# A change to a kernel

A Trainium2 kernel in raw Bass. Each change is traced through the code before it is run; then its result is given, and at the end why.

## The inputs

From the reference program:

~~~python
kernel_name = 'mk_seq_preln_d1_jaxref_r8_90a8a0'
~~~

The reference program's inputs, by name, type and shape:

~~~text
L0_attn_hidden_states: float32 [4, 512, 512]
L0_attn_Wq: float32 [4096, 512]
L0_attn_Wk: float32 [1024, 512]
L0_attn_Wv: float32 [1024, 512]
L0_attn_Wo: float32 [512, 4096]
L0_attn_Wg: float32 [4096, 512]
L0_attn_Win: float32 [32, 512]
L0_attn_dt_bias: float32 [32]
L0_attn_A_log_bias: float32 [32]
L0_attn_gnorm_w: float32 [128]
L0_ffn_W: float32 [512, 512]
L0_ffn_b: float32 [512]
L0_ffn_Wq: float32 [256, 512]
L0_ffn_Wk: float32 [256, 512]
L0_ffn_A: float32 [8, 16, 512]
L0_ffn_Bm: float32 [8, 512, 16]
~~~

## The kernel

This version passes the check below. Parts that the changes do not touch are left out, as marked.

~~~python
from contextlib import ExitStack
import numpy as np
import concourse.bass as bass
from concourse import mybir
ALU = mybir.AluOpType
ACT = mybir.ActivationFunctionType
AX = mybir.AxisListType
F32 = mybir.dt.float32
F32R = mybir.dt.float32r
P = 128
B, L, HID = 4, 512, 512
H, KVH, D = 32, 8, 128
C = 128
BL = 32
TB = C // BL
HG = H // KVH
NC = L // C
KT = HID // P
NT = B * NC
GW = HG * D
# ... lines 21 to 27 stand in the diff
LEAST_DT = 2.0 ** -60
def wait_ge(engine, sem, count):
# ... lines 30 to 40 stand in the diff
    for i, (lhs, rhs) in enumerate(pairs):
        if half and i == len(pairs) // 2:
            wait_ge(pe, *half)
        for j, (a, e) in enumerate(((0, 0), (1, 0), (0, 1))):
            mm = pe.matmul(out, lhs[a], rhs[e], start=(i == 0 and j == 0), stop=(i == len(pairs) - 1 and j == 2))
    return mm
def x_parts(keep, b, kt, t):
    return keep["shared"][:, b * KT + kt, 0, t], keep["shared"][:, b * KT + kt, 1, t]
def project(pe, keep, w, w0, b, into):
    return wide(pe, into[:, :, :].rearrange("p h t -> p (h t)"),
                [((w[0][:, kt, w0:w0 + D], w[1][:, kt, w0:w0 + D]), x_parts(keep, b, kt, slice(0, L))) for kt in range(KT)])
def rotate(dve, keep, bank, s):
    half, x = D // 2, bank[:, :, :].rearrange("p h t -> p (h t)")
    rope_a, rope_b, sin = keep["rope_a"], keep["rope_b"], keep["sin"]
    dve.tensor_tensor(rope_a[:, s, :], x, keep["cos"][:, :], ALU.mult)
    dve.tensor_tensor(rope_b[0:half, s, :], x[half:D, :], sin[0:half, :], ALU.mult)
    dve.tensor_tensor(rope_b[half:D, s, :], x[0:half, :], sin[half:D, :], ALU.mult).then_inc(keep["rope_terms"], 1)
def add_rope(pool, keep, n, b, r):
    s = (b + r) % 2
    pool.wait_ge(keep["rope_terms"], ROPED * n + r + 1)
# ... lines 61 to 68 stand in the diff
            return ctx.enter_context(nc.sbuf_tensor(name, shape, dt))
        def pb(name, shape):
            return ctx.enter_context(nc.psum_tensor(name, shape, F32))
        def sem(name):
            return ctx.enter_context(nc.semaphore(name))
        xin = sb("n_xin", [P, NT, HID])
# ... lines 75 to 79 left out
        xn = sb("n_xn", [P, NORM_SLOTS, HID])
        xt = sb("n_xt", [P, NORM_SLOTS, KT, P])
        win = sb("n_win", [P, KT, H])
# ... lines 83 to 99 stand in the diff
        pre_set, ex_set, u1_set, df_set, rc_set, ln_set, log_set = (sem(f"n_{n}_set") for n in (
            "pre", "ex", "u1", "df", "rc", "ln", "log"))
        gg_set, G_set, wexp_set, eg_set = sem("n_gg_set"), sem("n_G_set"), sem("n_wexp_set"), sem("n_eg_set")
        dt_set, dt_up_set, ln_dt_set, ln_dt_min = sem("n_dt_set"), sem("n_dt_up_set"), sem("n_ln_dt_set"), sem("n_ln_dt_min")
        row_set = [sem(f"n_row_set{k}") for k in range(TAB)]
        tabs_done, tabs_saved, g_out = sem("n_tabs_done"), sem("n_tabs_saved"), sem("n_g_out")
        block = ctx.enter_context(nc.Block())
# ... lines 107 to 140 stand in the diff
                pool.wait_ge(w_hi, j + 1)
                pool.tensor_tensor(dst(w[1], i), part(w_raw, i), dst(w[0], i).bitcast(F32), ALU.subtract).then_inc(w_lo, 1)
            pool.memset(ident[:, :], 0.0).then_inc(const_set, 1)
# ... lines 144 to 148 left out
            for b in range(B):
                c0, c1 = b * NC, (b + 1) * NC
                pool.wait_ge(mv_set, c1)
# ... lines 152 to 167 stand in the diff
            def statistics(b):
# ... lines 169 to 176 left out
            def normalise(i):
# ... lines 178 to 181 left out
                dve.tensor_scalar(xn[:, i % NORM_SLOTS, :], xin[:, i, :], mv[:, i, 0:1], rstd[:, i:i + 1],
                                  ALU.subtract, ALU.mult).then_inc(xn_set, 1)
            def low_part(i):
# ... lines 185 to 195 stand in the diff
                for i in range(b * NC, (b + 1) * NC):
                    if i % NC == 2 and b + 1 < B:
                        statistics(b + 1)
# ... lines 199 to 215 stand in the diff
            dve.wait_ge(df_set, 2)
            dve.wait_ge(log_set, 1)
            dve.tensor_tensor(ln[:, :], ln[:, :], df[:, :], ALU.subtract).then_inc(ln_set, 1)
# ... lines 219 to 225 left out
            for c in range(NC):
                at = slice(c * C, (c + 1) * C)
                scan = dve.tensor_tensor_scan(G[:, at], ones[:, :], gg[:, at], 0.0, ALU.mult, ALU.add)
            scan.then_inc(G_set, 1)
            dve.wait_ge(G_set, 1)
# ... lines 231 to 241 stand in the diff
                act.wait_ge(xt_done, i + 1)
                act.activation(x_part(0, i), pt[i % 2][:, :, :], ACT.Copy)
                if i >= NORM_SLOTS:
                    act.wait_ge(dt_done, i - NORM_SLOTS + 1)
                    act.wait_ge(lo_set, i - NORM_SLOTS + 1)
                act.activation(xt[:, i % NORM_SLOTS, :, :], pt[i % 2][:, :, :], ACT.Copy).then_inc(xt_saved, 1)
# ... lines 248 to 292 stand in the diff
                    pe.wait_ge(xt_saved, i - 1)
                for k in range(KT):
                    t = pe.transpose(pt[i % 2][:, k, :], xn[:, i % NORM_SLOTS, k * P:(k + 1) * P], ident[:, :])
# ... lines 296 to 301 stand in the diff
                                  start=(k == 0), stop=(k == KT - 1))
# ... lines 303 to 333 stand in the diff
        def sb(name, shape, dt=F32):
            return ctx.enter_context(nc.sbuf_tensor(name, shape, dt))
        def pb(name):
# ... lines 337 to 347 stand in the diff
        e_row = sb("e_row", [P, 2, HG, C])
        probs = sb("probs", [P, 2, HG, C])
        q_part = [sb(f"q_{e}", [P, HG, C], F32R) for e in ("hi", "lo")]
        k_part = [sb(f"k_{e}", [P, L], F32R) for e in ("hi", "lo")]
# ... lines 352 to 363 left out
        p_proj = [pb(f"p_proj{i}") for i in range(3)]
        p_y = [pb(f"p_y{i}") for i in range(2)]
        p_score, p_cst = (pb(n) for n in ("p_score", "p_cst"))
        p_tok = keep["p_tok"]
# ... lines 368 to 390 stand in the diff
        def unit(n, at):
            return UNITS * n + (at if ahead(n) else GATE_UNIT.index(at))
        def bank(n, b, at):
            return p_proj[BANKS[at] if ahead(n) else LAST_BANKS[GATE_UNIT.index(at)]]
# ... lines 395 to 403 left out
        def has_last(n):
            return not (isinstance(n, int) and n == 0)
        def more(n, c, by):
# ... lines 407 to 418 stand in the diff
                return table[c, b, bass.ds(g, 1)].rearrange("a h t -> a (h t)").to_broadcast([P, HG * C])
            def load_g(g, b, c):
                sp.dma_start(g_row[:, c % 2].rearrange("p h t -> p (h t)"), rows_of(g_dram, g, b, c)).then_inc(g_in[c % 2], 16)
            def load_e(g, b, c):
# ... lines 423 to 428 stand in the diff
                sp.dma_start(keep["gn"][:, :], io["gnorm_w"].rearrange("(p a) -> p a", a=1)).then_inc(keep["gn_in"], 16)
            def step(g, b, n):
                if not ahead(n):
                    for s in range(2):
                        sp.wait_ge(z_out[s], 16 * TB * (n - 2))
# ... lines 434 to 439 stand in the diff
                        sp.wait_ge(decay_set, m + 1)
# ... lines 441 to 455 left out
                    if not ahead(n):
                        for k in (SLOTS + 2 * c, SLOTS + 2 * c + 1):
# ... lines 458 to 465 stand in the diff
                            load_half("wq_t", g + 1, 2)
# ... lines 467 to 479 left out
        def _(pe):
# ... lines 481 to 488 stand in the diff
            def bank_free(n, b, at):
# ... lines 490 to 506 left out
            def next_unit(g, b, n, at):
                if not ahead(n):
                    return
# ... lines 510 to 532 stand in the diff
                if c == 0:
# ... lines 534 to 536 left out
                at = slice(c * C, (c + 1) * C)
                wide(pe, p_score[:, :, :], [([w[:, at] for w in k_part], [w[:, :, :] for w in q_part])]).then_inc(score_done, 1)
# ... lines 539 to 552 stand in the diff
                pe.wait_ge(probs_set, m + 1)
# ... lines 554 to 578 stand in the diff
                    chunk_state(n, c)
# ... lines 580 to 586 stand in the diff
                gates(g, b, n, 3)
# ... lines 588 to 605 stand in the diff
                    lo = dve.tensor_tensor(dst(wq[1], i), part(w_raw, i), dst(wq[0], i).bitcast(F32), ALU.subtract)
                lo.then_inc(q_split, 1)
# ... lines 608 to 673 left out
            def step(g, b, n):
# ... lines 675 to 683 left out
                rotate_next(g, b, n, K_UNIT, 0)
# ... lines 685 to 691 stand in the diff
                    q_low(n, b, c + 1)
                    make_z(n, c - 1)
                    opening_lows(n, (2 * c, 2 * c + 1))
                    rotate_next(g, b, n, Q_UNIT[c - 1], c)
# ... lines 696 to 703 stand in the diff
                make_z(n, 2)
# ... lines 705 to 716 left out
            make_z(LAST, 3)
# ... lines 718 to 726 stand in the diff
# ... lines 727 to 749 left out
            def squares(n, c):
                act.wait_ge(y_done, NC * n + c + 1)
                wait_ge(act, squares_set, NC * n + c)
                for h in range(HG):
# ... lines 754 to 777 stand in the diff
                    for k in pieces:
                        opening_high(act, keep, k)
            def step(g, b, n):
# ... lines 781 to 784 left out
# ... lines 785 to 791 stand in the diff
                for c in (1, 2):
# ... lines 793 to 800 stand in the diff
                if ahead(n):
# ... lines 802 to 804 left out
# ... lines 805 to 814 stand in the diff
                        act.wait_ge(unit_done, unit(n, Q_UNIT[3]) + 1)
# ... lines 816 to 821 left out
        def _(pool):
# ... lines 823 to 825 left out
            def row_landed(n, c):
                pool.wait_ge(g_in[c % 2], 16 * (2 * n + c // 2 + 1))
# ... lines 828 to 839 stand in the diff
# ... lines 840 to 844 left out
            def first():
# ... lines 846 to 849 left out
# ... lines 850 to 865 stand in the diff
# ... lines 866 to 887 left out
QA = E * DK + E * R // 2
# ... lines 889 to 954 left out
def heads(pe, keep, out, s, j, slot, opening=False, some=range(HP)):
# ... lines 956 to 965 left out
def output_stage(nc, io, keep):
    ident, raw_in, z_out, hi_set, lo_set, heads_done, z_hi, z_lo = (keep[k] for k in (
        "ident", "raw_in", "z_out", "hi_set", "lo_set", "heads_done", "z_hi", "z_lo"))
    tokens = keep["tokens"]
    SCALE = 1.0 / float(np.sqrt(np.float32(DK)))
    with ExitStack() as ctx:
        def sb(name, shape, dt=F32):
            return ctx.enter_context(nc.sbuf_tensor(name, shape, dt))
        def pb(name, shape=(P, HID)):
            return ctx.enter_context(nc.psum_tensor(name, list(shape), F32))
        def sem(name):
            return ctx.enter_context(nc.semaphore(name))
# ... lines 978 to 983 left out
        xt_part = [sb(f"xt_{n}", [P, KT, P], F32R) for n in ("hi", "lo")]
# ... lines 985 to 991 left out
        xn = sb("xn", [P, HID])
# ... lines 993 to 995 left out
        small_in = sem("small_in")
# ... lines 997 to 1000 left out
        xt_done, qk_done, keys_saved, prod_set, sc_set, mx_set, nmx_set, ew_set = (sem(s) for s in (
            "xt_done", "qk_done", "keys_saved", "prod_set", "sc_set", "mx_set", "nmx_set", "ew_set"))
# ... lines 1003 to 1024 left out
        def ahead(i):
            same = [(i + 1, j) for j in range(1, NP)] if has_before(i) and has_ahead(i, 1) else []
            return same + ([(i + 2, 0)] if has_ahead(i, 2) else [])
        @block.sync
        def _(sp):
            def load_x(b, u):
                sp.dma_start(tokens[:, u % 2, :], rows(io["x"], b, u)).then_inc(x_in[u % 2], 16)
# ... lines 1032 to 1250 left out
def build(nc, io):
    with ExitStack() as ctx:
        def sb(stack, name, shape, dt=F32):
# ... lines 1254 to 1259 stand in the diff
                "shared": sb(ctx, "shared", [P, H // 2, 2, HID], F32R),
                "gn": sb(ctx, "gn", [P, 1]),
                "p_tok": ctx.enter_context(nc.psum_tensor("p_tok", [P, HG, P], F32))}
        assert B * KT == H // 2 and L == HID
        keep["wq"] = [sb(ctx, f"wq_{part_}", [P, KT, GW], F32R) for part_ in ("hi", "lo")]
# ... lines 1265 to 1271 stand in the diff
        keep["z_hi"], keep["z_lo"] = (
            [w[:, :, :].rearrange("p k n -> p (k n)")[:, s * HP * P:(s + 1) * HP * P].rearrange("p (h t) -> p h t", h=HP)
             for s in range(2)] for w in keep["wq"])
        with ExitStack() as inner:
            keep["tab"] = sb(inner, "tab", [P, NC, TAB, B * H])
            keep["cos"] = sb(inner, "cos", [P, L])
            keep["sin"] = sb(inner, "sin", [P, L])
# ... lines 1279 to 1287 stand in the diff
        output_stage(nc, io, keep)
def rope_tables():
    inv = (1.0 / np.float32(10000.0) ** (np.arange(0, D, 2, dtype=np.float32) / np.float32(D))).astype(np.float32)
    ang = np.arange(L, dtype=np.float32)[:, None] * inv
    cos, sin = np.cos(ang).T, np.sin(ang).T
    return (np.ascontiguousarray(np.concatenate([cos, cos]), np.float32),
            np.ascontiguousarray(np.concatenate([-sin, sin]), np.float32))
def kernel(**inputs):
# ... lines 1296 to 1300 left out
    cos, sin = rope_tables()
    t = _np.ascontiguousarray
    by_group = lambda w, n: t(w.reshape(KVH, n, HID).transpose(0, 2, 1))
    arrays = {
# ... lines 1305 to 1307 left out
        "A_log_bias": t(a["L0_attn_A_log_bias"]),
# ... lines 1309 to 1315 stand in the diff
        "wqa_t": t(_np.concatenate([a["L0_ffn_Wq"].T, a["L0_ffn_A"][:E // 2].reshape(E * R // 2, HID).T,
# ... lines 1317 to 1322 left out
    io = {k: nc.dram_tensor(f"in_{k}", v.shape, _mybir.dt.from_np(v.dtype), kind="ExternalInput").ap()
          for k, v in arrays.items()}
# ... lines 1325 to 1328 left out
~~~

## The check

Each version is built for the chip and then run in the instruction-level simulator with its race detector on. The run must end, and the outputs must be finite and agree with the reference within bounds. A version can fail by a data race, a semaphore race, a deadlock, NaN or inf, wrong values, a read of memory that it has not written, or a refusal by the build. The simulator fills memory that was never written with NaN and refuses most reads of bytes that still belong to an earlier tile.

## Change 1, to the kernel above

~~~diff
--- before.py
+++ after.py
@@ -21,7 +21,7 @@
 EPS = 1e-5
 E, DK, R = 8, 32, 16
 NORM_SLOTS = 3
-UNITS = 10
+UNITS = 9
 ROPED = 1 + HG
 TAB = 2
 T_BIAS, T_W = range(TAB)
@@ -30,11 +30,12 @@
     if not isinstance(count, int) or count > 0:
         engine.wait_ge(sem, count)
 def part(w_raw, i):
-    return w_raw[i][:, :].rearrange("p (k n) -> p k n", k=KT if i == 0 else KT // 2)
+    return w_raw[0][:, 0:KT * D].rearrange("p (k n) -> p k n", k=KT) if i == 0 else (
+        w_raw[i][:, :].rearrange("p (k n) -> p k n", k=KT // 2))
 def dst(w, i):
     return w[:, :, :] if i == 0 else w[:, (i - 1) * 2:i * 2, :]
-def kv_piece(io, g):
-    return io["wkv_t"][bass.ds(g, 1)].rearrange("a (k p) n -> p (a k) n", p=P)
+def k_piece(io, g):
+    return io["wk_t"][bass.ds(g, 1)].rearrange("a (k p) n -> p (a k) n", p=P)
 def half_piece(w, g, i):
     return w[bass.ds(g, 1), (i - 1) * 2 * P:i * 2 * P].rearrange("a (k p) n -> p (a k) n", p=P)
 def wide(pe, out, pairs, half=None):
@@ -61,8 +62,9 @@
     out = keep["k"][:, b % 2, :] if r == 0 else keep["q"][b % 2][:, r - 1, :]
     pool.tensor_tensor(out, keep["rope_a"][:, s, :], keep["rope_b"][:, s, :], ALU.add).then_inc(keep["roped"], 1)
 def norm_stage(nc, io, keep):
-    shared, tab, ident, g_dram, e_dram, w_raw, wkv, wq, wg = (keep[k] for k in (
-        "shared", "tab", "ident", "g_dram", "e_dram", "w_raw", "wkv", "wq", "wg"))
+    shared, tab, ident, g_dram, e_dram, w_raw, wk, wq, wg = (keep[k] for k in (
+        "shared", "tab", "ident", "g_dram", "e_dram", "w_raw", "wk", "wq", "wg"))
+    v_dram, v_out, v_tok = keep["v_dram"], keep["v_out"], keep["v_tok"]
     assert B * H == P
     with ExitStack() as ctx:
         def sb(name, shape, dt=F32):
@@ -83,17 +85,22 @@
         hcol = sb("n_hcol", [P, 3])
         ones = sb("n_ones", [P, C])
         pre, ab, ex, u1, ln, df, rc, gg, G, wexp, dt, dt_up, ln_dt, eg = (xin[:, i, :] for i in range(14))
-        rows = sb("n_rows", [P, TAB, L])
+        rows = [ab, u1]
+        wv = [wg, [sb(f"n_wv_{part_}", [P, KT, GW], F32R) for part_ in ("hi", "lo")]]
+        v_rows = [xin[:, i, :] for i in (14, 15)] + [xn[:, i, :] for i in range(2)]
         pt = [pb(f"n_pt{i}", [P, KT, P]) for i in range(2)]
         pdt = pb("n_pdt", [P, L])
-        ptab = [pb(f"n_ptab{k}", [P, NC, P]) for k in range(TAB)]
+        ptab = pb("n_ptab", [P, NC, P])
         p_proj = [pb(f"n_p_proj{i}", [P, HG, P]) for i in range(2)]
+        pv = [keep["p_tok"][:, :, :].rearrange("p h t -> p (h t)"), pb("n_pv1", [P, L])]
         x_in = [sem(f"n_x_in{b}") for b in range(B)]
         x_first = sem("n_x_first")
-        small_in = sem("n_small_in")
-        kv_in, q_in, g_in, trig_in = sem("n_kv_in"), sem("n_q_in"), sem("n_g_in"), sem("n_trig_in")
-        unit_done, rope_terms, roped, v_set = sem("n_unit_done"), keep["rope_terms"], keep["roped"], keep["v_set"]
-        w_hi, w_lo = sem("n_w_hi"), sem("n_w_lo")
+        small_in, win_in = sem("n_small_in"), sem("n_win_in")
+        k_in, q_in, g_in, trig_in = sem("n_k_in"), sem("n_q_in"), sem("n_g_in"), sem("n_trig_in")
+        wv_in = [sem(f"n_wv_in{i}") for i in range(2)]
+        unit_done, rope_terms, roped = sem("n_unit_done"), keep["rope_terms"], keep["roped"]
+        v_done, v_set = sem("n_v_done"), sem("n_v_set")
+        w_hi, w_lo, wv_lo = sem("n_w_hi"), sem("n_w_lo"), sem("n_wv_lo")
         const_set, acol_set = sem("n_const_set"), sem("n_acol_set")
         stats_set, mv_set, var_set, rstd_set, xn_set = (sem(f"n_{n}_set") for n in ("stats", "mv", "var", "rstd", "xn"))
         xt_done, xt_saved, lo_set, dt_done = sem("n_xt_done"), sem("n_xt_saved"), sem("n_lo_set"), sem("n_dt_done")
@@ -107,34 +114,62 @@
         def x_part(e, i):
             b, c = i // NC, i % NC
             return shared[:, b * KT:(b + 1) * KT, e, c * P:(c + 1) * P]
+        TABLES = 4
+        V_LAG, TABLES_AT = 3, 9
+        def v_place(v):
+            if v >= 2 * NT - 2:
+                return (keep["k"][:, 1, :], v_tok[:, 1, :, :].rearrange("p c d -> p (c d)"))[v - (2 * NT - 2)]
+            return xin[:, v, :] if v < NT - 2 else v_rows[v % 4]
+        def v_place_free(v):
+            return 0 if v < NT + 2 or v >= 2 * NT - 2 else v - 3
         @block.sync
         def _(sp):
             def load_x(b):
                 sp.dma_start(xin[:, b * NC:(b + 1) * NC, :],
                              io["x"][b * L:(b + 1) * L, :].rearrange("(c p) n -> p c n", p=P)).then_inc(x_in[b], 16)
+            def store_v(v):
+                half, i = v // NT, v % NT
+                sp.wait_ge(v_set, v + 1)
+                sp.dma_start(v_dram[half * HG:(half + 1) * HG, i].rearrange("g s d -> s g d"),
+                             v_place(v).rearrange("p (g d) -> p g d", g=HG)).then_inc(v_out, 16)
             sp.dma_start(xin[:, 0:2, :], io["x"][0:2 * P, :].rearrange("(c p) n -> p c n", p=P)).then_inc(x_first, 16)
             sp.dma_start(xin[:, 2:NC, :], io["x"][2 * P:L, :].rearrange("(c p) n -> p c n", p=P)).then_inc(x_in[0], 16)
-            sp.dma_start(win[:, :, :], io["win_t"].rearrange("(k p) h -> p k h", p=P)).then_inc(small_in, 16)
+            for i in (1, 2):
+                sp.dma_start(part(w_raw, i), half_piece(io["wv_t"], 0, i)).then_inc(wv_in[0], 16)
+            sp.dma_start(win[:, :, :], io["win_t"].rearrange("(k p) h -> p k h", p=P)).then_inc(win_in, 16)
             load_x(1)
+            load_x(2)
+            load_x(3)
             for b in range(B):
                 at = slice(b * H, (b + 1) * H)
                 sp.dma_start(hcol[at, 0:1], io["dt_bias"].rearrange("(h a) -> h a", a=1)).then_inc(small_in, 16)
                 sp.dma_start(hcol[at, 1:2], io["A_log_bias"].rearrange("(h a) -> h a", a=1)).then_inc(small_in, 16)
-            load_x(2)
-            sp.dma_start(part(w_raw, 0), kv_piece(io, 0)).then_inc(kv_in, 16)
-            load_x(3)
+            sp.dma_start(part(w_raw, 0), k_piece(io, 0)).then_inc(k_in, 16)
+            sp.dma_start(keep["cos"][:, :], io["cos_t"]).then_inc(trig_in, 16)
+            sp.dma_start(keep["sin"][:, :], io["sin_t"]).then_inc(trig_in, 16)
+            sp.wait_ge(wv_lo, 2)
+            for i in (1, 2):
+                sp.dma_start(part(w_raw, i), half_piece(io["wv_t"], 1, i)).then_inc(wv_in[1], 16)
+            for v in range(8):
+                store_v(v)
+            sp.wait_ge(w_lo, 2)
             for i in (1, 2):
                 sp.dma_start(part(w_raw, i), half_piece(io["wq_t"], 0, i)).then_inc(q_in, 16)
-            sp.dma_start(keep["cos"][:, :], io["cos_t"]).then_inc(trig_in, 16)
-            sp.dma_start(keep["sin"][:, :], io["sin_t"]).then_inc(trig_in, 16)
-            sp.wait_ge(w_lo, 3)
+            for v in range(8, NT):
+                store_v(v)
+            sp.wait_ge(w_lo, 5)
             for i in (1, 2):
                 sp.dma_start(part(w_raw, i), half_piece(io["wg_t"], 0, i)).then_inc(g_in, 16)
+            for v in range(NT, NT + TABLES):
+                store_v(v)
             sp.wait_ge(G_set, 1)
             sp.dma_start(g_dram.rearrange("c b g h t -> (b g h) c t"), G[:, :].rearrange("h (c t) -> h c t", t=C)).then_inc(g_out, 16)
             sp.wait_ge(eg_set, 1)
             sp.dma_start(e_dram.rearrange("c b g h t -> (b g h) c t"), eg[:, :].rearrange("h (c t) -> h c t", t=C)).then_inc(g_out, 16)
+            for v in range(NT + TABLES, 2 * NT):
+                store_v(v)
             sp.wait_ge(g_out, 32)
+            sp.wait_ge(v_out, 16 * (2 * NT - 2))
         @block.gpsimd
         def _(pool):
             def w_low(j, w, i):
@@ -152,16 +187,15 @@
                 pool.tensor_scalar(var[:, c0:c1], mv[:, c0:c1, 1], EPS, None, ALU.add).then_inc(var_set, 1)
                 pool.wait_ge(var_set, b + 1)
                 pool.tensor_tensor(rstd[:, c0:c1], var[:, c0:c1], mhalf[:, c0:c1], ALU.pow).then_inc(rstd_set, 1)
-                if b == 1:
-                    w_low(0, wkv, 0)
-            w_low(1, wq, 1)
-            w_low(2, wq, 2)
+            w_low(2, wv[1], 1)
+            w_low(3, wv[1], 2)
+            w_low(4, wk, 0)
+            w_low(5, wq, 1)
+            w_low(6, wq, 2)
             add_rope(pool, keep, 0, 0, 0)
-            add_rope(pool, keep, 0, 0, 1)
-            w_low(3, wg, 1)
-            add_rope(pool, keep, 0, 0, 2)
-            w_low(4, wg, 2)
-            for r in range(3, ROPED):
+            w_low(7, wg, 1)
+            w_low(8, wg, 2)
+            for r in range(1, ROPED):
                 add_rope(pool, keep, 0, 0, r)
         @block.vector
         def _(dve):
@@ -185,11 +219,10 @@
                 dve.wait_ge(xt_saved, i + 1)
                 dve.tensor_tensor(x_part(1, i), xt[:, i % NORM_SLOTS], x_part(0, i).bitcast(F32), ALU.subtract).then_inc(lo_set, 1)
             def rotate_tile(r):
-                unit = r if r == 0 else r + 1
-                dve.wait_ge(unit_done, unit + 1)
+                dve.wait_ge(unit_done, r + 1)
                 if r >= 2:
                     dve.wait_ge(roped, r - 1)
-                rotate(dve, keep, p_proj[unit % 2], r % 2)
+                rotate(dve, keep, p_proj[r % 2], r % 2)
             dve.wait_ge(const_set, 3)
             statistics(0)
             for b in range(B):
@@ -199,17 +232,17 @@
                     normalise(i)
                     if i >= 2:
                         low_part(i - 2)
-                    if i == 11:
-                        dve.wait_ge(trig_in, 32)
-                        rotate_tile(0)
+                    if i == V_LAG:
+                        for h in (1, 2):
+                            dve.wait_ge(w_hi, h)
+                            dve.tensor_tensor(dst(wv[0][1], h), part(w_raw, h), dst(wv[0][0], h).bitcast(F32),
+                                              ALU.subtract).then_inc(wv_lo, 1)
             low_part(NT - 2)
             low_part(NT - 1)
             dve.wait_ge(ex_set, 1)
             dve.tensor_scalar(u1[:, :], ex[:, :], 1.0, None, ALU.add).then_inc(u1_set, 1)
             dve.wait_ge(u1_set, 1)
             dve.scalar_tensor_tensor(df[:, :], u1[:, :], -1.0, ex[:, :], ALU.add, ALU.subtract).then_inc(df_set, 1)
-            rotate_tile(1)
-            rotate_tile(2)
             dve.wait_ge(df_set, 1)
             dve.wait_ge(rc_set, 1)
             dve.tensor_tensor(df[:, :], df[:, :], rc[:, :], ALU.mult).then_inc(df_set, 1)
@@ -231,11 +264,12 @@
             dve.wait_ge(ln_dt_set, 1)
             dve.tensor_tensor(ln_dt[:, :], ln_dt[:, :], pre[:, :], ALU.min).then_inc(ln_dt_min, 1)
             dve.wait_ge(ln_dt_min, 1)
-            dve.tensor_tensor(rows[:, T_BIAS, :], ln_dt[:, :], G[:, :], ALU.subtract).then_inc(row_set[T_BIAS], 1)
-            rotate_tile(3)
+            dve.tensor_tensor(rows[T_BIAS][:, :], ln_dt[:, :], G[:, :], ALU.subtract).then_inc(row_set[T_BIAS], 1)
             dve.wait_ge(wexp_set, 1)
-            dve.tensor_tensor(rows[:, T_W, :], dt[:, :], wexp[:, :], ALU.mult).then_inc(row_set[T_W], 1)
-            rotate_tile(4)
+            dve.tensor_tensor(rows[T_W][:, :], dt[:, :], wexp[:, :], ALU.mult).then_inc(row_set[T_W], 1)
+            dve.wait_ge(trig_in, 32)
+            for r in range(ROPED):
+                rotate_tile(r)
         @block.scalar
         def _(act):
             def halves(i):
@@ -248,45 +282,65 @@
             def w_high(w, i, loaded, count):
                 act.wait_ge(loaded, count)
                 act.activation(dst(w[0], i), part(w_raw, i), ACT.Copy).then_inc(w_hi, 1)
-            act.wait_ge(small_in, 16 * (1 + 2 * B))
-            act.activation(hcol[:, 2:3], hcol[:, 1:2], ACT.Exp).then_inc(acol_set, 1)
+            def save_v(v):
+                act.wait_ge(v_done, v + 1)
+                if v_place_free(v):
+                    act.wait_ge(v_out, 16 * v_place_free(v))
+                if v in (NT - 2, NT - 1, NT, NT + 1):
+                    act.wait_ge(xt_done, NT)
+                act.activation(v_place(v), pv[v % 2][:, :], ACT.Copy).then_inc(v_set, 1)
             for i in range(NT):
                 halves(i)
-                if i == 5:
-                    w_high(wkv, 0, kv_in, 16)
-                if i == 8:
-                    w_high(wq, 1, q_in, 32)
+                if i == 0:
+                    w_high(wv[0], 1, wv_in[0], 32)
+                    w_high(wv[0], 2, wv_in[0], 32)
                 if i == 9:
-                    w_high(wq, 2, q_in, 32)
-                if i == 13:
-                    act.wait_ge(unit_done, 2)
-                    act.activation(keep["v_t"][:, :], p_proj[1][:, :, :].rearrange("p h t -> p (h t)"), ACT.Copy).then_inc(v_set, 1)
+                    w_high(wv[1], 1, wv_in[1], 32)
+                    w_high(wv[1], 2, wv_in[1], 32)
+                if i == 11:
+                    w_high(wk, 0, k_in, 16)
+                    act.wait_ge(small_in, 16 * 2 * B)
+                    act.activation(hcol[:, 2:3], hcol[:, 1:2], ACT.Exp).then_inc(acol_set, 1)
+                if i >= V_LAG:
+                    save_v(i - V_LAG)
+            for v in range(NT - V_LAG, NT):
+                save_v(v)
             act.wait_ge(dt_done, NT)
+            act.wait_ge(v_out, 16 * (NT - 2))
             act.activation(ab[:, :], pdt[:, :], ACT.Abs, bias=hcol[:, 0:1]).then_inc(pre_set, 1)
             act.wait_ge(pre_set, 1)
             act.activation(ex[:, :], ab[:, :], ACT.Exp, scale=-1.0).then_inc(ex_set, 1)
             act.activation(pre[:, :], pdt[:, :], ACT.Identity, bias=hcol[:, 0:1]).then_inc(pre_set, 1)
-            w_high(wg, 1, g_in, 32)
+            save_v(NT)
             act.wait_ge(u1_set, 1)
             act.activation(ln[:, :], u1[:, :], ACT.Ln).then_inc(log_set, 1)
             act.wait_ge(log_set, 1)
             act.activation(rc[:, :], ln[:, :], ACT.Exp, scale=-1.0).then_inc(rc_set, 1)
-            w_high(wg, 2, g_in, 32)
+            save_v(NT + 1)
             act.wait_ge(dt_up_set, 1)
             act.activation(ln_dt[:, :], dt_up[:, :], ACT.Ln).then_inc(ln_dt_set, 1)
+            save_v(NT + 2)
+            w_high(wq, 1, q_in, 32)
+            w_high(wq, 2, q_in, 32)
+            save_v(NT + 3)
             act.wait_ge(G_set, 1)
             for c in range(NC):
                 at = slice(c * C, (c + 1) * C)
                 w = act.activation(wexp[:, at], G[:, at], ACT.Exp, scale=-1.0, bias=G[:, (c + 1) * C - 1:(c + 1) * C])
             w.then_inc(wexp_set, 1)
             act.activation(eg[:, :], G[:, :], ACT.Exp).then_inc(eg_set, 1)
+            for v in range(NT + 4, NT + TABLES_AT):
+                save_v(v)
+            w_high(wg, 1, g_in, 32)
+            w_high(wg, 2, g_in, 32)
             for j, k in enumerate((T_BIAS, T_W)):
                 act.wait_ge(tabs_done, j + 1)
-                act.activation(tab[:, :, k, :], ptab[k][:, :, :], ACT.Copy).then_inc(tabs_saved, 1)
+                act.activation(tab[:, :, k, :], ptab[:, :, :], ACT.Copy).then_inc(tabs_saved, 1)
+            for v in range(NT + TABLES_AT, 2 * NT):
+                save_v(v)
         @block.tensor
         def _(pe):
             pe.wait_ge(const_set, 4)
-            pe.wait_ge(small_in, 16 * (1 + 2 * B))
             def turn(i):
                 pe.wait_ge(xn_set, i + 1)
                 if i >= 2:
@@ -296,6 +350,8 @@
                 t.then_inc(xt_done, 1)
             def dt_rows(i):
                 b, c = i // NC, i % NC
+                if i == 0:
+                    pe.wait_ge(win_in, 16)
                 pe.wait_ge(xt_saved, i + 1)
                 for k in range(KT):
                     m = pe.matmul(pdt[b * H:(b + 1) * H, c * P:(c + 1) * P], win[:, k, :], xt[:, i % NORM_SLOTS, k, :],
@@ -303,31 +359,48 @@
                 m.then_inc(dt_done, 1)
             def turn_table(k):
                 pe.wait_ge(row_set[k], 1)
+                if k:
+                    pe.wait_ge(tabs_saved, 1)
                 for c in range(NC):
-                    t = pe.transpose(ptab[k][:, c, :], rows[:, k, c * C:(c + 1) * C], ident[:, :])
+                    t = pe.transpose(ptab[:, c, :], rows[k][:, c * C:(c + 1) * C], ident[:, :])
                 t.then_inc(tabs_done, 1)
-            def project_q(h):
-                if h == 1:
-                    pe.wait_ge(v_set, 1)
-                else:
-                    pe.wait_ge(rope_terms, max(h, 1))
-                project(pe, keep, wq, h * D, 0, p_proj[h % 2]).then_inc(unit_done, 1)
+            def values(v):
+                half, i = v // NT, v % NT
+                if i == 0:
+                    if half:
+                        pe.wait_ge(w_lo, 2)
+                    else:
+                        pe.wait_ge(wv_lo, 2)
+                pe.wait_ge(lo_set, i + 1)
+                if v >= 2:
+                    pe.wait_ge(v_set, v - 1)
+                wide(pe, pv[v % 2][:, :], [(x_parts(keep, i // NC, kt, slice(i % NC * P, (i % NC + 1) * P)),
+                                            (wv[half][0][:, kt, :], wv[half][1][:, kt, :])) for kt in range(KT)]).then_inc(v_done, 1)
+            def project_tile(r):
+                if r == 0:
+                    pe.wait_ge(w_lo, 3)
+                    pe.wait_ge(lo_set, NC)
+                if r == 1:
+                    pe.wait_ge(w_lo, 5)
+                if r >= 2:
+                    pe.wait_ge(rope_terms, r - 1)
+                project(pe, keep, *((wq, (r - 1) * D) if r else (wk, 0)), 0, p_proj[r % 2]).then_inc(unit_done, 1)
             for i in range(NT):
                 turn(i)
                 if i:
                     dt_rows(i - 1)
-                if i == 9:
-                    pe.wait_ge(w_lo, 1)
-                    pe.wait_ge(lo_set, NC)
-                    project(pe, keep, wkv, 0, 0, p_proj[0]).then_inc(unit_done, 1)
-                if i == 12:
-                    project(pe, keep, wkv, D, 0, p_proj[1]).then_inc(unit_done, 1)
+                if i >= V_LAG:
+                    values(i - V_LAG)
             dt_rows(NT - 1)
-            pe.wait_ge(w_lo, 3)
-            for h in range(HG):
-                project_q(h)
+            for v in range(NT - V_LAG, NT + TABLES_AT):
+                values(v)
             for k in (T_BIAS, T_W):
                 turn_table(k)
+            for r in range(ROPED):
+                project_tile(r)
+                values(NT + TABLES_AT + r)
+            for v in range(NT + TABLES_AT + ROPED, 2 * NT):
+                values(v)
 def attention_stage(nc, io, keep):
     shared, tab, ident, g_dram, e_dram, z_dram = (keep[k] for k in ("shared", "tab", "ident", "g_dram", "e_dram", "z_dram"))
     with ExitStack() as ctx:
@@ -337,11 +410,10 @@
             return ctx.enter_context(nc.psum_tensor(name, [P, HG, P], F32))
         def sem(name):
             return ctx.enter_context(nc.semaphore(name))
-        w_raw, wkv, wq, wg = (keep[k] for k in ("w_raw", "wkv", "wq", "wg"))
-        k, q, v_t = keep["k"], keep["q"], keep["v_t"]
+        w_raw, wk, wq, wg = (keep[k] for k in ("w_raw", "wk", "wq", "wg"))
+        k, q, v_tok, v_dram = keep["k"], keep["q"], keep["v_tok"], keep["v_dram"]
         q.append(sb("q1", [P, HG, L]))
         k_tok = sb("k_tok", [P, NC, D])
-        v_tok = sb("v_tok", [P, NC, D])
         stab = sb("stab", [P, 2, NC, TAB, HG])
         xw = sb("xw", [P, 2, HG, D])
         g_row = sb("g_row", [P, 2, HG, C])
@@ -368,23 +440,24 @@
         w_in = [sem(f"w_in{i}") for i in range(3)]
         g_in = [sem(f"g_in{i}") for i in range(2)]
         e_in = [sem(f"e_in{i}") for i in range(2)]
+        v_in = [sem(f"v_in{i}") for i in range(2)]
         z_out = keep["z_out"]
-        rope_terms, roped, v_set = keep["rope_terms"], keep["roped"], keep["v_set"]
+        rope_terms, roped = keep["rope_terms"], keep["roped"]
         unit_done, score_done, y_done = sem("unit_done"), sem("score_done"), sem("y_done")
         cst_done, tok_done = sem("cst_done"), sem("tok_done")
         probs_set, state_set, qs_set, z_set = sem("probs_set"), sem("state_set"), sem("qs_set"), sem("z_set")
         turned = sem("turned")
         gate_set, tanh_set, decay_set = sem("gate_set"), sem("tanh_set"), sem("decay_set")
-        k_split, v_split, q_split, g_split = sem("k_split"), sem("v_split"), sem("q_split"), sem("g_split")
-        wk_hi, wv_hi, wq_hi, wg_hi = sem("wk_hi"), sem("wv_hi"), sem("wq_hi"), sem("wg_hi")
+        k_split, q_split, g_split = sem("k_split"), sem("q_split"), sem("g_split")
+        wk_hi, wq_hi, wg_hi = sem("wk_hi"), sem("wq_hi"), sem("wg_hi")
         squares_set, tok_saved = sem("squares_set"), sem("tok_saved")
         masked_set, xw_set = sem("masked_set"), sem("xw_set")
         q_hi_set, q_lo_set, k_hi_set, k_lo_set = sem("q_hi_set"), sem("q_lo_set"), sem("k_hi_set"), sem("k_lo_set")
         svar_set, srstd_set, stab_set, const_set = sem("svar_set"), sem("srstd_set"), sem("stab_set"), sem("const_set")
         block = ctx.enter_context(nc.Block())
-        K_UNIT, V_UNIT, Q_UNIT, GATE_UNIT = 0, 9, (2, 4, 6, 7), (1, 3, 5, 8)
+        K_UNIT, Q_UNIT, GATE_UNIT = 0, (2, 4, 6, 7), (1, 3, 5, 8)
         LAST = B * KVH - 1
-        BANKS = (0, 1, 2, 1, 0, 2, 1, 0, 2, 1)
+        BANKS = (0, 1, 2, 0, 1, 2, 0, 1, 2)
         LAST_BANKS = (0, 1, 2, 0)
         def ahead(n):
             return not (isinstance(n, int) and n == LAST)
@@ -407,12 +480,17 @@
             return not (isinstance(n, int) and NC * n + c + by >= NC * B * KVH)
         def group_ahead(g):
             return not (isinstance(g, int) and g == KVH - 1)
+        def v_loads(g, b):
+            return 16 * (B // 2 * g + b // 2 + 1)
         def e_slot(b, c):
             return (3 * b + c - 1) % 2
         @block.sync
         def _(sp):
-            def load_kv(g):
-                sp.dma_start(part(w_raw, 0), kv_piece(io, g)).then_inc(w_in[0], 16)
+            def load_k(g):
+                sp.dma_start(part(w_raw, 0), k_piece(io, g)).then_inc(w_in[0], 16)
+            def load_v(g, b):
+                sp.dma_start(v_tok[:, b % 2], v_dram[bass.ds(g, 1), b * NC:(b + 1) * NC].rearrange(
+                    "a c s d -> s (a c) d")).then_inc(v_in[b % 2], 16)
             def load_half(w, g, i):
                 sp.dma_start(part(w_raw, i), half_piece(io[w], g, i)).then_inc(w_in[i], 16)
             def rows_of(table, g, b, c):
@@ -423,6 +501,7 @@
                 s = e_slot(b, c)
                 sp.dma_start(e_row[:, s].rearrange("p h t -> p (h t)"), rows_of(e_dram, g, b, c)).then_inc(e_in[s], 16)
             def first():
+                load_v(0, 0)
                 load_g(0, 0, 0)
                 load_g(0, 0, 1)
                 load_e(0, 0, 1)
@@ -434,6 +513,12 @@
                     sp.wait_ge(y_done, NC * n)
                     for k in range(SLOTS):
                         load_opening(sp, io, keep, k)
+                if ahead(n):
+                    if has_last(n):
+                        sp.wait_ge(y_done, NC * n)
+                    else:
+                        sp.wait_ge(keep["v_out"], 16 * 2 * NT)
+                    load_v(g + (b + 1) // B, (b + 1) % B)
                 for c in range(NC):
                     m = NC * n + c
                     if more(n, c, 2):
@@ -458,8 +543,8 @@
                             load_opening(sp, io, keep, k)
                     if group_ahead(g):
                         if b == 0 and c == 1:
-                            wait_ge(sp, v_split, g)
-                            load_kv(g + 1)
+                            wait_ge(sp, k_split, g)
+                            load_k(g + 1)
                         if b == 0 and c == 2:
                             wait_ge(sp, g_split, 2 * g)
                             load_half("wq_t", g + 1, 1)
@@ -481,8 +566,6 @@
             def taken(n, at):
                 if at in GATE_UNIT:
                     wait_ge(pe, gate_set, NC * n + GATE_UNIT.index(at) + 1)
-                elif at == V_UNIT:
-                    pe.wait_ge(v_set, n + 2)
                 else:
                     r = 0 if at == K_UNIT else 1 + Q_UNIT.index(at)
                     pe.wait_ge(rope_terms, ROPED * (n + 1) + r + 1)
@@ -510,23 +593,15 @@
                 bank_free(n, b, at)
                 if b == B - 1 and at == K_UNIT:
                     pe.wait_ge(k_split, g + 1)
-                if b == B - 1 and at == V_UNIT:
-                    pe.wait_ge(v_split, g + 1)
                 if b == B - 1 and at == Q_UNIT[0]:
                     pe.wait_ge(q_split, g + 1)
-                w, w0 = (wkv, 0) if at == K_UNIT else (wkv, D) if at == V_UNIT else (wq, Q_UNIT.index(at) * D)
+                w, w0 = (wk, 0) if at == K_UNIT else (wq, Q_UNIT.index(at) * D)
                 project(pe, keep, w, w0, (b + 1) % B, bank(n, b, at)).then_inc(unit_done, 1)
             def k_turn(n, b):
                 pe.wait_ge(roped, ROPED * n + 1)
-                wait_ge(pe, tok_saved, 2 * n)
+                wait_ge(pe, tok_saved, n)
                 for c in range(NC - 1):
                     t = pe.transpose(p_tok[:, c, :], k[:, b % 2, c * C:(c + 1) * C], ident[:, :])
-                t.then_inc(tok_done, 1)
-            def v_turn(n):
-                pe.wait_ge(v_set, n + 1)
-                pe.wait_ge(tok_saved, 2 * n + 1)
-                for c in range(NC):
-                    t = pe.transpose(p_tok[:, c, :], v_t[:, c * C:(c + 1) * C], ident[:, :])
                 t.then_inc(tok_done, 1)
             def scores(n, c):
                 m = NC * n + c
@@ -539,14 +614,14 @@
             def chunk_state(n, c):
                 pe.wait_ge(xw_set, 3 * n + c + 1)
                 if c == 0:
-                    pe.wait_ge(tok_saved, 2 * n + 1)
+                    pe.wait_ge(tok_saved, n + 1)
                 wait_ge(pe, state_set, 3 * n + c)
                 pe.matmul(p_cst[:, :, :], k_tok[:, c, :], xw[:, c % 2, :, :], start=True, stop=True).then_inc(cst_done, 1)
-            def mix(n, c):
+            def mix(g, b, n, c):
                 m = NC * n + c
                 wait_ge(pe, z_set, m - 1)
                 if c == 0:
-                    pe.wait_ge(tok_saved, 2 * n + 2)
+                    pe.wait_ge(v_in[b % 2], v_loads(g, b))
                 else:
                     pe.wait_ge(qs_set, 3 * n + c)
                     pe.wait_ge(state_set, 3 * n + c)
@@ -554,25 +629,24 @@
                 for h in range(HG):
                     if c:
                         pe.matmul(p_y[c % 2][:, h, :], qs[:, h, :], state[:, c % 2, h, :], start=True, stop=False)
-                    mm = pe.matmul(p_y[c % 2][:, h, :], probs[:, c % 2, h, :], v_tok[:, c, :], start=(c == 0), stop=True)
+                    mm = pe.matmul(p_y[c % 2][:, h, :], probs[:, c % 2, h, :], v_tok[:, b % 2, c, :], start=(c == 0), stop=True)
                 mm.then_inc(y_done, 1)
             def first():
                 k_turn(0, 0)
-                v_turn(0)
             def straight(first, step):
                 first()
                 for n in range(LAST + 1):
                     step(n // B, n % B, n)
             def first_heads(n, some):
                 if not ahead(n):
-                    pe.wait_ge(tok_saved, 2 * n + 2)
+                    pe.wait_ge(tok_saved, n + 1)
                     heads(pe, keep, p_tok[:, :, :].rearrange("p h t -> p (h t)"), 0, 0, 0, opening=True, some=some)
             def step(g, b, n):
                 scores(n, 0)
                 next_unit(g, b, n, K_UNIT)
                 chunk_state(n, 0)
                 gates(g, b, n, 0)
-                mix(n, 0)
+                mix(g, b, n, 0)
                 for c in (1, 2):
                     scores(n, c)
                     next_unit(g, b, n, Q_UNIT[c - 1])
@@ -580,7 +654,7 @@
                     gates(g, b, n, c)
                     if c == 2:
                         first_heads(n, range(0, 2))
-                    mix(n, c)
+                    mix(g, b, n, c)
                 next_unit(g, b, n, Q_UNIT[2])
                 scores(n, 3)
                 next_unit(g, b, n, Q_UNIT[3])
@@ -588,18 +662,14 @@
                 first_heads(n, range(2, 4))
                 if ahead(n):
                     k_turn(n + 1, b + 1)
-                next_unit(g, b, n, V_UNIT)
-                mix(n, 3)
-                if ahead(n):
-                    v_turn(n + 1)
+                mix(g, b, n, 3)
                 first_heads(n, range(4, HP))
             straight(first, step)
         @block.vector
         def _(dve):
-            def kv_low(hi_sem, done, g, w0):
-                dve.wait_ge(hi_sem, g)
-                dve.tensor_tensor(wkv[1][:, :, w0:w0 + D], part(w_raw, 0)[:, :, w0:w0 + D],
-                                  wkv[0][:, :, w0:w0 + D].bitcast(F32), ALU.subtract).then_inc(done, 1)
+            def k_low_weights(g):
+                dve.wait_ge(wk_hi, g)
+                dve.tensor_tensor(wk[1][:, :, :], part(w_raw, 0), wk[0][:, :, :].bitcast(F32), ALU.subtract).then_inc(k_split, 1)
             def q_low_weights(g):
                 for i in (1, 2):
                     dve.wait_ge(wq_hi, 2 * g + (i - 2))
@@ -685,7 +755,7 @@
                 make_state(n, b, 0)
                 make_gate(g, b, n, 0)
                 if group_ahead(g) and b == B - 2:
-                    kv_low(wk_hi, k_split, g + 1, 0)
+                    k_low_weights(g + 1)
                 for c in (1, 2):
                     make_probs(n, c)
                     scale_q(g, b, n, c)
@@ -696,8 +766,6 @@
                     turn_z(n, c - 1)
                     make_state(n, b, c)
                     make_gate(g, b, n, c)
-                    if c == 1 and group_ahead(g) and b == B - 1:
-                        kv_low(wv_hi, v_split, g + 1, D)
                 rotate_next(g, b, n, Q_UNIT[2], 3)
                 make_probs(n, 3)
                 scale_q(g, b, n, 3)
@@ -718,9 +786,9 @@
             turn_z(LAST, 3)
         @block.scalar
         def _(act):
-            def kv_high(done, g, w0):
+            def k_high_weights(g):
                 act.wait_ge(w_in[0], 16 * g)
-                act.activation(wkv[0][:, :, w0:w0 + D], part(w_raw, 0)[:, :, w0:w0 + D], ACT.Copy).then_inc(done, 1)
+                act.activation(wk[0][:, :, :], part(w_raw, 0), ACT.Copy).then_inc(wk_hi, 1)
             def half_high(w, i, done, loads):
                 act.wait_ge(w_in[i], 16 * loads)
                 act.activation(dst(w[0], i), part(w_raw, i), ACT.Copy).then_inc(done, 1)
@@ -754,24 +822,14 @@
                     s = act.activation(square[:, h, :], p_y[c % 2][:, h, :], ACT.Square, scale=2.0 / float(np.sqrt(D)),
                                        accum_out=ssum[:, c, h:h + 1])
                 s.then_inc(squares_set, 1)
-            def save_v_rows(n, b):
-                act.wait_ge(unit_done, unit(n, V_UNIT) + 1)
-                act.wait_ge(tok_done, 2 * n + 2)
-                act.activation(v_t[:, :], bank(n, b, V_UNIT)[:, :, :].rearrange("p h t -> p (h t)"), ACT.Copy).then_inc(v_set, 1)
             def save_k(n):
-                act.wait_ge(tok_done, 2 * n + 1)
+                act.wait_ge(tok_done, n + 1)
                 wait_ge(act, cst_done, 3 * n)
                 act.activation(k_tok[:, 0:NC - 1, :], p_tok[:, 0:NC - 1, :], ACT.Copy).then_inc(tok_saved, 1)
-            def save_v(n):
-                act.wait_ge(tok_done, 2 * n + 2)
-                wait_ge(act, xw_set, 3 * n)
-                wait_ge(act, y_done, NC * n)
-                act.activation(v_tok[:, :, :], p_tok[:, :, :], ACT.Copy).then_inc(tok_saved, 1)
             def first():
                 k_high(0, 0)
                 save_k(0)
                 q_high(0, 0, 0)
-                save_v(0)
                 make_decay(0, 0, 0)
             def opening_highs(n, pieces):
                 if not ahead(n):
@@ -785,7 +843,7 @@
                 make_tanh(g, b, n, 0)
                 if group_ahead(g) and b == B - 2:
                     act.wait_ge(unit_done, unit(n, K_UNIT) + 1)
-                    kv_high(wk_hi, g + 1, 0)
+                    k_high_weights(g + 1)
                 if not ahead(n):
                     act.wait_ge(keep["gn_in"], 16)
                 opening_highs(n, (0, 1))
@@ -793,8 +851,6 @@
                     squares(n, c - 1)
                     q_high(n, b, c + 1)
                     make_decay(n, b, c + 1)
-                    if c == 1 and group_ahead(g) and b == B - 1:
-                        kv_high(wv_hi, g + 1, D)
                     make_tanh(g, b, n, c)
                     opening_highs(n, (2 * c, 2 * c + 1))
                 squares(n, 2)
@@ -805,10 +861,8 @@
                 if ahead(n):
                     save_k(n + 1)
                     q_high(n + 1, b + 1, 0)
-                    save_v_rows(n, b)
                     if group_ahead(g) and b == B - 1:
                         half_high(wg, 1, wg_hi, 2 * g + 2)
-                    save_v(n + 1)
                     if group_ahead(g) and b == B - 1:
                         half_high(wg, 2, wg_hi, 2 * g + 2)
                     if group_ahead(g) and b == B - 2:
@@ -828,12 +882,12 @@
             def mask(n, c):
                 pool.affine_select(out=g_row[:, c % 2], in_=g_row[:, c % 2], compare_op=ALU.is_ge, fill=masked,
                                    base=0, pattern=[[0, HG], [1, C]], channel_multiplier=-1).then_inc(masked_set, 1)
-            def make_xw(n, b, c):
+            def make_xw(g, n, b, c):
                 if c == 0:
-                    pool.wait_ge(tok_saved, 2 * n + 2)
+                    pool.wait_ge(v_in[b % 2], v_loads(g, b))
                     pool.wait_ge(stab_set, n + 1)
                 wait_ge(pool, cst_done, 3 * n + (c - 1 if c else 0))
-                v = v_tok[:, c, :].unsqueeze(1).to_broadcast([P, HG, D])
+                v = v_tok[:, b % 2, c, :].unsqueeze(1).to_broadcast([P, HG, D])
                 w = stab[:, b % 2, c, T_W, :].unsqueeze(2).to_broadcast([P, HG, D])
                 pool.tensor_tensor(xw[:, c % 2], v, w, ALU.mult).then_inc(xw_set, 1)
             def rms(n, c):
@@ -850,16 +904,18 @@
                 row_landed(0, 1)
                 mask(0, 1)
             def step(g, b, n):
-                make_xw(n, b, 0)
+                make_xw(g, n, b, 0)
                 if has_last(n):
                     rms(n - 1, 3)
-                make_xw(n, b, 1)
+                make_xw(g, n, b, 1)
                 row_landed(n, 2)
                 if ahead(n):
+                    if not has_last(n):
+                        pool.wait_ge(keep["v_out"], 16 * 2 * NT)
                     add_rope(pool, keep, n + 1, b + 1, 0)
                 mask(n, 2)
                 rms(n, 0)
-                make_xw(n, b, 2)
+                make_xw(g, n, b, 2)
                 row_landed(n, 3)
                 if ahead(n):
                     add_rope(pool, keep, n + 1, b + 1, 1)
@@ -1254,6 +1310,7 @@
             return stack.enter_context(nc.sbuf_tensor(name, shape, dt))
         keep = {"g_dram": nc.dram_tensor("g_scratch", [NC, B, KVH, HG, C], F32).ap(),
                 "e_dram": nc.dram_tensor("e_scratch", [NC, B, KVH, HG, C], F32).ap(),
+                "v_dram": nc.dram_tensor("v_scratch", [KVH, NT, P, D], F32).ap(),
                 "z_dram": nc.dram_tensor("z_scratch", [NT, 2, P, H, C // 2], F32).ap(),
                 "ident": sb(ctx, "ident", [P, P]),
                 "w_raw": [sb(ctx, f"w_raw{i}", [P, 2 * GW]) for i in range(3)],
@@ -1265,7 +1322,7 @@
         keep["q0"] = sb(ctx, "q0", [P, HG, L])
         keep["z_out"] = [ctx.enter_context(nc.semaphore(f"z_out{i}")) for i in range(2)]
         keep["raw_in"] = [ctx.enter_context(nc.semaphore(f"raw_in{i}")) for i in range(SLOTS)]
-        for name in ("gn_in", "hi_set", "lo_set", "heads_done", "rope_terms", "roped", "v_set"):
+        for name in ("gn_in", "hi_set", "lo_set", "heads_done", "rope_terms", "roped", "v_out"):
             keep[name] = ctx.enter_context(nc.semaphore(name))
         keep["raw"] = [r[:, :] for r in keep["w_raw"]] + [keep["q0"][:, 0:2, :].rearrange("p h t -> p (h t)")]
         keep["tokens"] = keep["q0"][:, 2:4, :]
@@ -1279,9 +1336,9 @@
             keep["rope_a"] = sb(inner, "rope_a", [P, 2, L])
             keep["rope_b"] = sb(inner, "rope_b", [P, 2, L])
             keep["k"] = sb(inner, "k", [P, 2, L])
-            keep["v_t"] = sb(inner, "v_t", [P, L])
+            keep["v_tok"] = sb(inner, "v_tok", [P, 2, NC, D])
             keep["q"] = [keep["q0"]]
-            for name, width in (("wkv", 2 * D), ("wg", GW)):
+            for name, width in (("wk", D), ("wg", GW)):
                 keep[name] = [sb(inner, f"{name}_{part_}", [P, KT, width], F32R) for part_ in ("hi", "lo")]
             norm_stage(nc, io, keep)
             attention_stage(nc, io, keep)
@@ -1309,7 +1366,8 @@
         "gnorm_w": t(a["L0_attn_gnorm_w"]),
         "wq_t": by_group(a["L0_attn_Wq"], GW),
         "wg_t": by_group(a["L0_attn_Wg"], GW),
-        "wkv_t": t(_np.concatenate([by_group(a["L0_attn_Wk"], D), by_group(a["L0_attn_Wv"], D)], axis=2)),
+        "wk_t": by_group(a["L0_attn_Wk"], D),
+        "wv_t": t(a["L0_attn_Wv"].reshape(2, GW, HID).transpose(0, 2, 1)),
         "wo_t": t(a["L0_attn_Wo"].T),
         "w_t": t(a["L0_ffn_W"].T),
         "b": t(a["L0_ffn_b"]),
~~~

### Trace

1. The hunks in order.
- UNITS becomes 9.
- `part`, `k_piece`: K weights alone go through `w_raw[0][:, 0:512]`.
- Norm buffers: `rows=[ab,u1]`, `wv=[wg,new]`, one `ptab`, `pv=[p_tok,n_pv1]`, `v_rows`. Norm semaphores: `v_done`, `v_set`, `wv_in`, `wv_lo`, `win_in`.
- Norm sync: 32 `store_v` DMAs into `v_dram`, all incrementing `v_out`.
- Norm Pool, Vector, Scalar and Tensor: reordered splits, `save_v`, `values`, all rotations at the end.
- Attention: V unit and V turns removed, `v_tok` double buffered, `load_v` on `v_in[b%2]`, `tok_saved` and `tok_done` counted once per n.
- Build: `v_scratch`, `v_out`, `v_tok`, `wk`. Host: `wk_t`, `wv_t`.

2. Space in the norm stage, per partition.
- Kept buffers: shared 65536, wq 16384, w_raw 12288, q0 8192, tab 4096, cos and sin 4096, rope 8192, k 4096, v_tok 4096, wk 4096, wg 16384, ident and gn 516. Sum 147972.
- Norm: xin 32768, xn 6144, xt 6144, win 512, ones 512, hcol 12, new wv 16384. Sum 62476.
- Total is 210448 of about 212,800. The small statistics tiles are in left-out lines; about 2,400 bytes remain for them, and 16-column tiles cost 64 to 384 bytes each. This fits on what is printed.
- PSUM: pt 2, pdt, ptab, p_proj 2, n_pv1, p_tok make 8 banks.

3. Weight split counts.
- `w_hi`: wv0 gives 1, 2; wv1 gives 3, 4; wk 5; wq 6, 7; wg 8, 9. Pool's `w_low(j)` waits j+1 for j = 2..8, which matches.
- `w_lo`: 2 after wv1, 3 after wk, 5 after wq. PE waits 2, 3 and 5 at the matching uses.
- `w_raw[1]` and `w_raw[2]` are reloaded after `wv_lo` 2, `w_lo` 2 and `w_lo` 5, each after both readers.
- `wg` hi is overwritten by ACT after `save_v(24)`, hence `v_done` 25, past the last half-0 product (v=15).

4. Does the order close a cycle?
- SP waits `w_lo` 5 with 16 stores issued. `w_lo` 5 needs ACT's wq copies, which follow `save_v(18)`. That waits `v_out` 16*(18-3)=240, and 15 stores suffice.
- `save_v(19)` waits 256: 16 stores, available. `save_v(20)` waits 272; store 16 comes after `w_lo` 5, already reachable.
- `save_v(24)` waits 336, store 20, behind `G_set` and `eg_set`; ACT issued `eg` earlier.
- PE at i=3: `values(0)` needs `wv_lo` 2 and `lo_set` 1; DVE has done `low_part(0)` at i=2 and waits only for ACT's `w_hi` 2, made at i=0. No cycle appears.

5. Values. `wide` gives out [128 tokens, 512] from x parts [K,128] and wv [K,512]; host `reshape(2, GW, HID).transpose(0, 2, 1)` matches. `v_dram[half*4:..., i]` as `s g d` matches `p (g d)`. Places v<14 are `xin[:, v]`, already normalised before `v_done`. v=14, 15 go to `xn` 0, 1 and v=16, 17 to `xin` 14, 15, all after `xt_done` NT.

6. What do the waits on `v_out` prove? Every store ends in `.then_inc(v_out, 16)`. ACT runs
`act.wait_ge(v_out, 16 * (NT - 2))`, i.e. 224, and then writes `ab`, which is `xin[:, 1, :]`. It has by then done `save_v(0)` to `save_v(15)`, so `v_set` is 16. SP's next stores, `for v in range(8, NT): store_v(v)`, wait only for `v_set`, so stores 14 and 15 can be in flight as well: 16 stores on the counter, 14 awaited.

7. Does the queue order save this? The Trainium skill's DMA page, on queues, rings and completion order, states that completion is not FIFO per issuing engine. Its text on why a DMA increments by 16 says that DMAs in flight sharing one semaphore can fill the count before an earlier one has landed, and asks for one semaphore per in-flight slot. Thus 224 can be met with increments of stores 14 and 15 while one of 0..13 still reads its `xin` row. ACT would then overwrite `xin[:, 1, :]`, or later `ex`, `pre` and the rest, under that read. No other line waits for an individual store.

8. The same shape recurs.
- `save_v(18)` waits 240 to reuse `xn[:, 0]` from store 14, while stores 15 and, once reached, others can count instead.
- At the end, `sp.wait_ge(v_out, 16 * (2 * NT - 2))` comes after all 32 stores are issued and waits for 30; stores 30 and 31 can stand in for an earlier one. `load_v(0, 0)` then reads `v_dram[0, 0:4]`.
- By contrast, the other printed streams split their counters: `x_first` against `x_in[0]`, `wv_in[0]` and `wv_in[1]`, `g_in[c % 2]`, `v_in[b % 2]`; `trig_in` and `g_out` are awaited at their full total.

9. Attention, briefly.
- `load_v(n+1)` waits `y_done` NC*n; the last `y_done` of n-1 follows `state_set`, hence `xw_set`, so Pool's reads of `v_tok` are over.
- `v_loads(g,b)` = 16*(2g + b//2 + 1): b=0 gives 16, b=2 gives 32, g=1 b=0 gives 48. At most one load per slot is outstanding.
- `k[:, 1]` and `v_tok[:, 1]` hold v=30, 31; their next writers, `add_rope` for n=1 and `load_v` for b=1, wait 16*32, the full total. These hold.
- `k_turn` waits `tok_saved` n, `chunk_state` n+1, `save_k` `tok_done` n+1: consistent. Nine units over three banks rotate evenly; `bank_free` is left out and is not judged.

10. Weighing. Nothing printed gives a deadlock, a refusal or a wrong formula. The partial waits on one shared DMA counter are present on every build, first at the 224 wait before `ab`. The overwritten row is the consequence, and the wait itself is what different increments can satisfy. If completions were taken as ordered on one queue the version would pass, but the skill denies that order. The forecast is a semaphore race at `v_out`.

Verdict before the run: it fails with a semaphore race (chance of passing: 25 in 100).

### Result

The version failed with a semaphore race.

~~~text
SemaphoreRace: Activation (I-500) waits for semaphore $112 v_out >= 224, which can be met by SP (I-75) (incremented it to 16), SP (I-77) (incremented it to 32), SP (I-79) (incremented it to 48), SP (I-81) (incremented it to 64), SP (I-83) (incremented it to 80), SP (I-85) (incremented it to 96), SP (I-87) (incremented it to 112), SP (I-89) (incremented it to 128), SP (I-94) (incremented it to 144), SP (I-96) (incremented it to 160), SP (I-98) (incremented it to 176), SP (I-100) (incremented it to 192), SP (I-102) (incremented it to 208), SP (I-104) (incremented it to 224) and also by SP (I-77) (incremented it to 32), SP (I-79) (incremented it to 48), SP (I-81) (incremented it to 64), SP (I-83) (incremented it to 80), SP (I-85) (incremented it to 96), SP (I-87) (incremented it to 112), SP (I-89) (incremented it to 128), SP (I-94) (incremented it to 144), SP (I-96) (incremented it to 160),
~~~

## Trying a fix

Steps 6 to 8 found this. `Activation (I-500)` is ACT's wait for `v_out >= 224` before `ab`; SP I-75 to I-104 are stores 0 to 13, and the cut alternatives omit I-75. The repair splits the counter by place, covering `save_v` and the end wait.

~~~diff
--- before.py
+++ after.py
@@ -101,4 +101,5 @@
         unit_done, rope_terms, roped = sem("n_unit_done"), keep["rope_terms"], keep["roped"]
         v_done, v_set = sem("n_v_done"), sem("n_v_set")
+        xin_out, row_out = sem("n_xin_out"), [sem(f"n_row_out{i}") for i in range(4)]
         w_hi, w_lo, wv_lo = sem("n_w_hi"), sem("n_w_lo"), sem("n_wv_lo")
         const_set, acol_set = sem("n_const_set"), sem("n_acol_set")
@@ -122,5 +123,9 @@
             return xin[:, v, :] if v < NT - 2 else v_rows[v % 4]
         def v_place_free(v):
-            return 0 if v < NT + 2 or v >= 2 * NT - 2 else v - 3
+            return 0 if v < NT + 2 or v >= 2 * NT - 2 else (v - (NT - 2)) // 4
+        def v_stored(v):
+            if v >= 2 * NT - 2:
+                return v_out
+            return xin_out if v < NT - 2 else row_out[v % 4]
         @block.sync
         def _(sp):
@@ -132,5 +137,5 @@
                 sp.wait_ge(v_set, v + 1)
                 sp.dma_start(v_dram[half * HG:(half + 1) * HG, i].rearrange("g s d -> s g d"),
-                             v_place(v).rearrange("p (g d) -> p g d", g=HG)).then_inc(v_out, 16)
+                             v_place(v).rearrange("p (g d) -> p g d", g=HG)).then_inc(v_stored(v), 16)
             sp.dma_start(xin[:, 0:2, :], io["x"][0:2 * P, :].rearrange("(c p) n -> p c n", p=P)).then_inc(x_first, 16)
             sp.dma_start(xin[:, 2:NC, :], io["x"][2 * P:L, :].rearrange("(c p) n -> p c n", p=P)).then_inc(x_in[0], 16)
@@ -170,5 +175,7 @@
                 store_v(v)
             sp.wait_ge(g_out, 32)
-            sp.wait_ge(v_out, 16 * (2 * NT - 2))
+            sp.wait_ge(xin_out, 16 * (NT - 2))
+            for stored in row_out:
+                sp.wait_ge(stored, 16 * NT // 4)
         @block.gpsimd
         def _(pool):
@@ -286,5 +293,5 @@
                 act.wait_ge(v_done, v + 1)
                 if v_place_free(v):
-                    act.wait_ge(v_out, 16 * v_place_free(v))
+                    act.wait_ge(v_stored(v), 16 * v_place_free(v))
                 if v in (NT - 2, NT - 1, NT, NT + 1):
                     act.wait_ge(xt_done, NT)
@@ -307,5 +314,5 @@
                 save_v(v)
             act.wait_ge(dt_done, NT)
-            act.wait_ge(v_out, 16 * (NT - 2))
+            act.wait_ge(xin_out, 16 * (NT - 2))
             act.activation(ab[:, :], pdt[:, :], ACT.Abs, bias=hcol[:, 0:1]).then_inc(pre_set, 1)
             act.wait_ge(pre_set, 1)
@@ -518,5 +525,5 @@
                         sp.wait_ge(y_done, NC * n)
                     else:
-                        sp.wait_ge(keep["v_out"], 16 * 2 * NT)
+                        sp.wait_ge(keep["v_out"], 16 * 2)
                     load_v(g + (b + 1) // B, (b + 1) % B)
                 for c in range(NC):
@@ -912,5 +919,5 @@
                 if ahead(n):
                     if not has_last(n):
-                        pool.wait_ge(keep["v_out"], 16 * 2 * NT)
+                        pool.wait_ge(keep["v_out"], 16 * 2)
                     add_rope(pool, keep, n + 1, b + 1, 0)
                 mask(n, 2)
~~~

Stores 0 to 13 alone reach 224 on `xin_out`. Each `row_out` carries four stores, and the next one on a slot follows the `v_set` that comes after the reuse wait, so no uncounted increment can stand in. `v_out` keeps stores 30 and 31, total 32. Five more semaphores are needed. The main risk is a fault the first one hid, likely in the left-out `bank_free` or in the new `y_done` wait ahead of SP's other loads. Chance of passing: 70 in 100.

The patched version passed the check.

The run confirms that the patched program has no race, deadlock or wrong value under the check; it was not run on a chip. The patch cures the fault and keeps the whole change. `save_v` now waits for the slot's own earlier stores. SP's added `xin_out` wait asks for the 224 that ACT already awaits before `ab`. No run tested the `row_out`, `xin_out` and `v_out` hunks apart.

## Why change 1 failed

The rule that decides the case is in the Trainium skill's DMA page: stores in flight that share a semaphore can fill a partial count early, because completion is not FIFO per issuing engine. A chip could thus store wrong V rows; not run there. Before the change no V row left through a DMA: ACT copied the V unit into `v_t`, and `v_set` ordered its reader.

The trace in hindsight. The forecast was right, by the right cause. Steps 6 and 7 decided it: 16 stores can be counted, 14 are awaited.

One aside in step 8 is false: at the 240 wait of `save_v(18)`, "stores 15 and, once reached, others can count instead". Only store 15 can: store 16 stands behind `sp.wait_ge(w_lo, 5)`, which needs the `wq` copies that ACT issues after `save_v(18)`.

Step 8's other partial wait, 480 of 512 at the end, has the same fault by the same count. So do the waits of `save_v(19)` to `save_v(29)`, which step 8 does not list: at `save_v(20)` the wait stands for 17 stores, while `v_set` 20 lets SP issue 20. The patched version replaces all of these with waits on `row_out` and, at the end, `xin_out`.

Its pass supports the space sum (210448 plus unseen tiles), the acyclic order in step 4 and the attention counts: the buffers, the order of copies and stores, and the `v_in`, `tok_saved` and `tok_done` counts are unchanged. Step 2 rested on left-out tiles, and step 9 left `bank_free` unjudged.

To carry over. When a change puts many DMAs on one semaphore and a consumer waits for a partial total, count the DMAs that can add to it by then, leaving out any ordered after the wait or after the increments that it counts. If that is more than the awaited number, the wait does not show that the wanted DMAs have landed.
